# A change to a kernel

A Trainium2 kernel in raw Bass. Each change is traced through the code before it is run; then its result is given, and at the end why.

## The inputs

From the reference program:

~~~python
kernel_name = 'mk_vit_tower_d2_tok_img512_r4_e273f9'
~~~

The reference program's inputs, by name, type and shape:

~~~text
x: float32 [128, 2, 104, 104]
L0_tok_gamma: float32 [10, 104, 104]
L0_tok_beta: float32 [10, 104, 104]
L0_tok_W: float32 [128, 10, 8, 8]
L0_tok_b: float32 [128]
L0_attn_positions: float32 [256, 128]
L0_attn_scales: float32 [256]
L0_attn_values: float32 [256, 128]
L0_attn_W_out: float32 [128, 128]
L0_attn_b_out: float32 [128]
L0_ffn_weight: float32 [128, 128]
L1_ffn_router_w: float32 [64, 128]
L1_ffn_bias: float32 [64]
L1_ffn_shared_w_gate: float32 [2, 64, 128]
L1_ffn_shared_w_up: float32 [2, 64, 128]
L1_ffn_shared_w_down: float32 [2, 128, 64]
L1_ffn_w_gate: float32 [64, 64, 128]
L1_ffn_w_up: float32 [64, 64, 128]
L1_ffn_w_down: float32 [64, 128, 64]
~~~

## The kernel

This version passes the check below. Parts that the changes do not touch are left out, as marked.

~~~python
from contextlib import ExitStack
import concourse.bass as bass
from concourse import mybir
ALU = mybir.AluOpType
ACT = mybir.ActivationFunctionType
AX = mybir.AxisListType
F32 = mybir.dt.float32
BF16 = mybir.dt.bfloat16
I32 = mybir.dt.int32
U32 = mybir.dt.uint32
RMAX = bass.bass_isa.ReduceOp.max
B, CH, S, PATCH, HP = 128, 2, 104, 8, 4
NI = S // PATCH
T = NI * NI
# ... lines 15 to 17 left out
N = B * T
TG = 4
GA = -(-T // TG)
# ... lines 21 to 36 left out
NY = T * TOPK
OUTSIDE = float(2 ** 20)
BIG = 1e30
HALF = (128, T - 128)
# ... lines 41 to 43 left out
NT = -(-(TOPK * T + NE - 1) // TG) * TG
# ... lines 45 to 64 left out
def do_parts(parts, first, stop, slots, period, i, u):
    for lag, fn in parts:
# ... lines 67 to 69 left out
def pipeline(eng, first, stop, parts, slots=2, begin=None, end=None):
    longest = max(lag for lag, _ in parts)
    begin = first if begin is None else begin
    end = stop + longest if end is None else end
    stretch(eng, begin, end, first + longest + slots, stop - 1, slots,
            lambda i, u: do_parts(parts, first, stop, slots, slots, i, u))
EVERY = 2
NS = min(GSTEPS[0][1], (NQ - SUMS) // EVERY)
def weave(eng, begin, end, stop, parts, slots, start, sums, sums_stop):
    period = max(2 * EVERY, slots)
    longest = max(lag for lag, _ in parts)
    def do(i, u):
# ... lines 82 to 86 left out
        do_parts(parts, 0, stop, slots, period, i, u)
# ... lines 88 to 91 left out
def braid(eng, begin, end, late, parts, r_first, r_stop):
    nb, period = B // 2, 6
    def do(i, u):
        third, m = (u - late) % 3, (u - late) // 3
        c = 2 * m + (third == 2)
        for kind, lag, fn in parts:
            if kind == 'b':
                g = period * i + (u - lag)
                if not isinstance(g, int) or 0 <= g < nb:
                    fn(g, (u - lag) % 2, 3 * i + (u - lag) // 2)
            elif third != 1:
                g = 4 * i + (c - lag)
                if not isinstance(g, int) or r_first <= g < r_stop:
                    fn(g, (c - lag) % 4, i + (c - lag) // 4)
    longest = max([lag for kind, lag, fn in parts if kind == 'r'])
    stretch(eng, begin, end, place_of(max(r_first + longest, 4 + longest), late), min(nb, place_of(r_stop, late)),
            period, do)
def halves(fn):
    return lambda g, slot, rnd: fn(g, slot % 2, 2 * rnd + slot // 2)
def tiles_of(g, total=T):
    return min(TG, total - TG * g) if isinstance(g, int) else TG
def build(nc, io):
    def dram(name, shape):
        return nc.dram_tensor(name, shape, F32, kind="Internal").ap()
    h1d = dram("h1d", (B, T, D))
# ... lines 117 to 119 left out
    gbd = nc.dram_tensor("gbd", (18, T * D), BF16, kind="Internal").ap()
    xed = dram("xed", (ZR + 128, XW))
    out = io["out"].rearrange("b t d -> (b t) d")
    with ExitStack() as ctx:
        def sb(name, shape, dt=F32, c=ctx):
            return c.enter_context(nc.sbuf_tensor(name, shape, dt))
        def sem(name):
            return ctx.enter_context(nc.semaphore(name))
        bank = [ctx.enter_context(nc.psum_tensor(f"bank{i}", [128, 512], F32)) for i in range(4)]
# ... lines 129 to 133 left out
        before = sb("before", [128, 128])
# ... lines 135 to 140 left out
        front(nc, io, sb, bank, wide, dict(
            ident=ident, identb=identb, ones=ones, onesb=onesb, before=before, beforeb=beforeb,
            eps_ln=eps_ln, tenth=tenth, wq=wq, fscale=fscale, mur=mur), h1d, gbd, ytk)
        back(nc, io, sb, sem, bank, wide, dict(
            ident=ident, identb=identb, ones=ones, onesb=onesb, before=before, beforeb=beforeb,
            wq=wq, fscale=fscale, mur=mur, eps_ln=eps_ln), h1d, h3d, h4d, xed, ytk, out)
def front(nc, io, sb0, bank, wide, c, h1d, gbd, ytk):
# ... lines 148 to 151 left out
    with ExitStack() as ctx:
# ... lines 153 to 155 left out
        H = sb("H", [128, T * D])
# ... lines 157 to 159 left out
        gam = sb("gam", [128, T, NCTX])
        bet = sb("bet", [128, T, NCTX])
# ... lines 162 to 203 left out
        mv1 = sb("mv1", [128, T, 2])
        hmax = sb("hmax", [128, T])
        hmin = sb("hmin", [128, T])
        hstd = sb("hstd", [128, T])
# ... lines 208 to 248 left out
        def store_rows(sp):
            sp.wait_ge(s_gpart, 5)
            for i in range(3):
                rows = gbd[6 * i:6 * i + 6, :].rearrange("r (p d) -> p r d", d=D)
                for half, (p0, m) in enumerate(((0, 128), (128, T - 128))):
# ... lines 254 to 304 left out
        def statistics(v):
            count = [0]
            def link(ins):
                count[0] += 1
                ins.then_inc(s_vc, 1)
                v.wait_ge(s_vc, count[0])
# ... lines 311 to 340 left out
            v.tensor_copy(mstdT[:, :], bank[2][0:18, 0:128]).then_inc(s_mT, 1)
        def squares(a):
# ... lines 343 to 346 left out
            for i in range(4):
                a.wait_ge(s_img[i], 16)
                if i == 3:
# ... lines 350 to 352 left out
                    a.activation(gbs[0:T - 128, 1, :, :].rearrange("p a d -> p (a d)"), wide[0][0:T - 128, 2 * D:4 * D],
# ... lines 354 to 370 left out
        def row_terms(pe):
# ... lines 372 to 374 left out
            for half, (p0, n) in enumerate(((0, 128), (128, T - 128))):
# ... lines 376 to 390 left out
        def turn_moments(pe):
            pe.wait_ge(s_mstd, 4)
            pe.transpose(bank[2][0:18, 0:128], mpairs[:, :, :, :].rearrange("p i k q -> p (i k q)"), ident[:, :])\
# ... lines 394 to 438 left out
        psY = [bank[0], bank[1]]
        psT, psO = bank[2], bank[3]
        psD, psE = wide
        with nc.Block() as block:
# ... lines 443 to 503 left out
            def _(pe):
# ... lines 505 to 544 left out
                def mix(g, slot, rnd):
# ... lines 546 to 563 left out
                pipeline(pe, 0, GA, [(2, cross), (4, turn_probs), (0, conv_x), (0, conv_gb), (1, turn), (4, mix)], begin=2)
# ... lines 565 to 571 left out
            def _(a):
# ... lines 573 to 607 left out
                def probs(g, slot, rnd):
# ... lines 609 to 625 left out
                pipeline(a, 0, GA, [(2, distance), (4, copy_eT), (2, inverse), (0, copy_h0), (1, copy_xT), (3, probs),
# ... lines 627 to 630 left out
            def _(v):
# ... lines 632 to 705 left out
                count = [0]
                s_vf = s_end
                def link(ins):
                    count[0] += 1
                    ins.then_inc(s_vf, 1)
                    v.wait_ge(s_vf, count[0])
# ... lines 712 to 750 left out
def back(nc, io, sb0, sem, bank, wide, c, h1d, h3d, h4d, xed, ytk, out):
    ident, identb, ones, onesb = c["ident"], c["identb"], c["ones"], c["onesb"]
    before, beforeb, wq, fscale, mur = c["before"], c["beforeb"], c["wq"], c["fscale"], c["mur"]
    NB = B // 2
    GR = GA
# ... lines 756 to 763 left out
    def entries(engine, table, first, count, top):
        return nc.values_load_multi_w_load_instructions(
            table[0:1, bass.ds(first, count)], engines=[engine], min_val=0, max_val=top,
# ... lines 767 to 807 left out
    xqb = sb_early("xqb", [128, 4, D], BF16)
    xqT = sb_early("xqT", [128, 4, D], BF16)
    h2 = sb_early("h2", [128, 2, 4, D])
    bstc = sb_early("bstc", [128, 4, 6])
    mvc = sb_early("mvc", [128, 4, 2])
    xn = sb_early("xn", [128, 2, 4, D])
    zsum = sb_early("zsum", [128, 2, 4])
    xnT = sb_early("xnT", [128, 2, T + 1])
    e0 = sb_early("e0", [128, 2, T + 1])
    e1 = sb_early("e1", [128, 2, T + 1])
    rzb = sb_early("rzb", [128, 4])
    h3 = sb_early("h3", [128, 2, 4, D])
    bstd = sb_early("bstd", [128, TG, 6])
    mvd = sb_early("mvd", [128, TG, 2])
    rc = sb_early("rc", [128, TG])
    sdc = sb_early("sdc", [128, TG])
    x4T = sb_early("x4T", [128, TG, D])
    lo = sb_early("lo", [128, TG, NE + 2])
    lr = sb_early("lr", [128, TG, NE + 2])
    t8 = sb_early("t8", [128, TG, 8])
    top1 = sb_early("top1", [128, 2, TG])
    slotm = sb_early("slotm", [128, TG, NE])
    valid = sb_early("valid", [128, TG, NE])
    dest = sb_early("dest", [128, TG, NE])
    dk = sb_early("dk", [128, TG, 8])
    zk = sb_early("zk", [128, TG, TOPK])
    ex = sb_early("ex", [128, TG, NE])
    zz = sb_early("zz4", [128, TG])
    d6 = sb_early("d6", [128, TG, TOPK])
    e6 = sb_early("e6", [128, TG, TOPK])
    s6 = sb_early("s6", [128, TG])
    den = sb_early("den", [128, TG])
    rden = sb_early("rden", [128, TG])
    th = sb_early("th", [128, TG, 2 * F])
    sa = sb_early("sa", [128, TG, 2 * F])
    hs = sb_early("hs", [128, TG, 2 * F])
    early.close()
    xin = sb("xin", [128, ES, TG, XW])
    xini = xin[:, :, :, :].bitcast(U32)
    xeT = sb("xeT", [128, 2, TG, 128])
    the = sb("the", [128, 2, TG, F])
    ae = sb("ae", [128, TG, F])
    hh = sb("hh", [128, 2, TG, F])
    hT = sb("hT", [F, 2, TG, 128])
    yo = sb("yo", [128, ES, TG, D])
    match = sb("match", [128, TG, TOPK])
    found = sb("found", [128, TG, 2, TOPK])
    gi = sb("gi", [128, EI, TG, 2])
    idxy = sb("idxy", [128, EI, TG], I32)
    yg = sb("yg", [128, 2, TG, TOPK, D])
    h4k = sb("h4k", [128, KEPT, TG, D])
    h4s, ot = h3s, h4
    n = {}
    for name in ("s_wt", "s_ws", "s_zr", "s_c", "upto_r", "s_c2", "s_h1",
                 "mrs_r", "xq_r", "q_r", "xqb_r", "qt_done", "xqT_r", "ffn_done", "h2_r", "bnc",
                 "mvc_r", "sdb_r", "rb_r", "xn_r", "xt_done2", "xnT_r", "s_done", "e_r", "pv_done", "rzb_r", "h3_r",
                 "bnd", "mvd_r", "sdc_r", "rc_r", "x4_r", "x4t_done", "x4T_r", "lo_done", "gate_done", "up_done", "lo_r", "top_r",
                 "rep_r", "mask_r", "nl_r", "cum_done", "slot_r", "valid_r", "dest0_r", "dest_r", "taken_r",
                 "dk_r", "zk_r", "idx_r", "which_r", "goal_r", "token_r", "ex_r", "d6_r", "e6_r", "s6_r", "den_r", "rden_r", "row_r",
                 "th_r", "sa_r", "hs_r", "sh_done", "h4_r",
                 "early_v", "early_p", "late_v", "late_p", "tab_ready", "tail_z", "paced",
                 "xet_done", "xeT_r", "geu_done", "the_r", "ae_r", "hh_r", "ht_done", "hT_r", "dn_done", "match_r", "found_r", "gi_r", "idxy_r", "yo_r",
                 "h4k_in", "add1_r", "add2_r", "add3_r", "ot_r"):
        n[name] = sem(name)
    h1_in = [sem(f"h1_in{i}") for i in range(2)]
    h3_out = [sem(f"h3_out{i}") for i in range(2)]
    h3_in = [sem(f"h3_in{i}") for i in range(4)]
    h4_out = [sem(f"h4_out{i}") for i in range(2)]
    scat = [sem(f"scat{i}") for i in range(4)]
    xin_in = [sem(f"xin_in{i}") for i in range(ES)]
    yo_out = [sem(f"yo_out{i}") for i in range(ES)]
    yg_in = [sem(f"yg_in{i}") for i in range(2)]
    h4_in = [sem(f"h4_in{i}") for i in range(2)]
    ot_out = [sem(f"ot_out{i}") for i in range(2)]
    pQT = bank[0][:, 0:256].bitcast(BF16)
    pF = bank[1]
    pX = (bank[0][:, 256:256 + T], bank[2][:, 2 * T:3 * T])
    pS0, pS1 = bank[2], bank[3]
    pP, rA = wide[0][:, 0:512], wide[0][:, 512:1024]
    rB, rC = wide[1][:, 0:512], wide[1][:, 512:1024]
    LATE = 5
    FILLED = 3
    WHOLE = (0, place_of(GA, LATE) + 1, LATE)
    CUT = place_of(GSTEPS[0][1], LATE) + 1
    eT_ = (bank[0], bank[2])
    eG = (bank[1], bank[3])
    eH = (wide[0][:, 0:512], wide[0][:, 512:1024])
    eO = (wide[1][:, 0:512], wide[1][:, 512:1024])
    SP, PE = mybir.EngineType.SP, mybir.EngineType.PE
    with nc.Block() as block:
        @block.gpsimd
        def _(p):
            p.memset(h1s[:, :, :, :], 0.0).then_inc(n["s_h1"], 1)
            p.memset(zrow[:, :], 0.0).then_inc(n["s_c"], 1)
            p.tensor_tensor(uptob[:, :], beforeb[:, :], identb[:, :], ALU.add).then_inc(n["upto_r"], 1)
            p.iota(jki[:, :], [[1, TG * TOPK]], base=-int(OUTSIDE), channel_multiplier=0)
            p.memset(lo[:, :, :], BIG)
            p.memset(taken[:, :], 0.0)
            p.memset(col[:, :], 0.0)
            p.iota(eiota[:, :], [[0, 2]], base=0, channel_multiplier=1)
            p.iota(tokeni[:, :], [[0, 1]], base=0, channel_multiplier=NY)
            p.iota(firsti[:, :], [[CR, NE]], base=1, channel_multiplier=0)
            p.iota(iiota[:, :], [[128, M0]], base=0, channel_multiplier=0).then_inc(n["s_c"], 1)
            def scatter(g, slot, rnd):
                nj = tiles_of(g)
                p.wait_ge(n["row_r"], g + 1)
                p.wait_ge(n["goal_r"], g + 1)
                p.wait_ge(n["idx_r"], g + 1)
                p.nop(nofuse=True)
                for j in range(nj):
                    for k in range(TOPK):
                        p.indirect_dma_start(
                            xed[:, :], bass.IndirectOffsetOnAxis(ap=idxs[:, slot, j, k:k + 1], axis=0),
                            xr[:, slot, j, :], None, bounds_check=ZR - 1, oob_is_err=False).then_inc(scat[slot], 16)
                        after(p, n["paced"], TOPK * TG * g + TOPK * j + k)
                        p.nop(nofuse=True)
                        p.memset(pace[:, :], 0.0).then_inc(n["paced"], 1)
            def spread(q, slot, rnd):
                p.wait_ge(n["idxy_r"], q + 1)
                p.wait_ge(n["yo_r"], q + 1)
                p.nop(nofuse=True)
                for j in range(TG):
                    p.indirect_dma_start(
                        ytk[:, :], bass.IndirectOffsetOnAxis(ap=idxy[:, slot, j:j + 1], axis=0),
                        yo[:, slot % ES, j, :], None, bounds_check=128 * NY - 1, oob_is_err=False)\
                        .then_inc(yo_out[slot % ES], 16)
                    after(p, n["paced"], TOPK * T + TG * q + j)
                    p.nop(nofuse=True)
                    p.memset(pace[:, :], 0.0).then_inc(n["paced"], 1)
            pipeline(p, 0, GR, [(0, scatter)], 4)
            pipeline(p, 0, NQ, [(0, spread)], EI)
        @block.sync
        def _(sp):
            def load_h1(g, slot, rnd):
                after(sp, n["h2_r"], g - 1)
                src = h1d[bass.ds(2 * g, 2), :, :].rearrange("b t d -> t b d")
                sp.dma_start(h1s[:, slot, 0:4:2, :], src[0:HALF[0]]).then_inc(h1_in[slot], 16)
                sp.dma_start(h1s[0:HALF[1], slot, 1:4:2, :], src[HALF[0]:T]).then_inc(h1_in[slot], 16)
            def store_h3(g, slot, rnd):
                sp.wait_ge(n["h3_r"], g + 1)
                dst = h3d[bass.ds(2 * T * g, 2 * T), :].rearrange("(b t) d -> t b d", t=T)
                sp.dma_start(dst[0:HALF[0]], h3[:, slot, 0:4:2, :]).then_inc(h3_out[slot], 16)
                sp.dma_start(dst[HALF[0]:T], h3[0:HALF[1], slot, 1:4:2, :]).then_inc(h3_out[slot], 16)
            sp.wait_ge(n["s_h1"], 1)
            def load_h3(g, slot, rnd):
                nj = tiles_of(g)
                last = 3 * (slot // 2) + 2 + slot % 2
                for p in range(2):
                    stored = 3 * rnd + (last - p) // 2 + 1
                    sp.wait_ge(h3_out[p], 32 * (min(stored, NB // 2) if isinstance(stored, int) else stored))
                after(sp, n["h4_r"], g - 3)
                sp.dma_start(h3s[:, slot, 0:nj, :],
                             h3d[bass.ds(TG * 128 * g, nj * 128), :].rearrange("(p j) d -> p j d", p=128))\
# ... lines 961 to 976 left out
            braid(sp, 2, place_of(GR + 2, LATE) + 1, LATE,
                  [('b', 0, load_h1), ('b', 2, load_weights), ('b', 3, store_h3), ('r', 3, halves(store_h4)), ('r', 0, load_h3)], 0, GR)
# ... lines 979 to 1017 left out
            scattered_up_to(GR)
            pipeline(sp, 0, NQ, rows, ES, begin=Q0, end=SUMS)
            spread_up_to(QS)
            sp.wait_ge(h4_out[0], 16 * (-(-GR // 2)))
            sp.wait_ge(h4_out[1], 16 * (GR // 2))
# ... lines 1023 to 1027 left out
            pipeline(sp, 0, GR, move_sums, begin=NS, end=C1)
            spread_up_to(NQ)
            for s in range(C1, GR + 2):
                if s < GR:
                    load_y(s, s % 2, s // 2, s < C1 + KEPT)
                store_out(s - 2, s % 2, (s - 2) // 2)
            sp.wait_ge(ot_out[0], 16 * (-(-GR // 2)))
            sp.wait_ge(ot_out[1], 16 * (GR // 2))
        @block.tensor
        def _(pe):
            def turn_q(g, slot, rnd):
# ... lines 1039 to 1043 left out
            def ffn(g, slot, rnd):
# ... lines 1045 to 1049 left out
            def turn_x(g, slot, rnd):
                pe.wait_ge(n["xn_r"], g + 1)
                after(pe, n["xnT_r"], g)
                for i in range(2):
                    for h, m in enumerate(HALF):
                        last = pe.transpose(pX[i][:, 128 * h:128 * h + m],
                                            xn[0:m, slot, 2 * i + h, :], ident[0:m, 0:m])
                last.then_inc(n["xt_done2"], 1)
            def scores(g, slot, rnd):
                pe.wait_ge(n["xnT_r"], g + 1)
                after(pe, n["e_r"], 2 * g)
                for i in range(2):
                    for h, m in enumerate(HALF):
                        dst = (pS0, pS1)[h][0:m, T * i:T * i + T]
                        last = pe.matmul(dst, xnT[:, i, 128 * h:128 * h + m], xnT[:, i, 0:T], start=True, stop=True)
                last.then_inc(n["s_done"], 1)
            def mix(g, slot, rnd):
                pe.wait_ge(n["e_r"], 2 * g + 2)
                after(pe, n["h3_r"], g)
                for i in range(2):
                    for h, m in enumerate(HALF):
                        parts = list(zip((e0, e1), HALF, (0, 1)))
                        for e, m2, h2_ in parts:
# ... lines 1073 to 1094 left out
            def shared_up(g, slot, rnd):
# ... lines 1096 to 1098 left out
                          start=True, stop=True).then_inc(n["up_done"], 1)
            def count(g, slot, rnd):
                nj = tiles_of(g)
                pe.wait_ge(n["upto_r"], 1)
                pe.wait_ge(n["mask_r"], g + 1)
                pe.wait_ge(n["lo_r"], g + 1)
                for j in range(nj):
                    dst = rB[:, 256 + j * NE:256 + (j + 1) * NE]
                    for i in range(nj):
                        pe.matmul(dst, uptob[:, :] if i < j else beforeb[:, :], mask[:, i, :],
                                  start=(i == 0), stop=(i == nj - 1))
                for i in range(nj):
                    last = pe.matmul(rB[:, 0:NE], onesb[:, :], mask[:, i, :], start=(i == 0), stop=(i == nj - 1))
                last.then_inc(n["cum_done"], 1)
            def shared_down(g, slot, rnd):
                pe.wait_ge(n["hs_r"], g + 1)
                for j in range(tiles_of(g)):
                    last = pe.matmul(rA[:, j * D:(j + 1) * D], hs[:, j, :], sdt[:, :], start=True, stop=True)
                last.then_inc(n["sh_done"], 1)
            def turn_e(q, slot, rnd):
                pe.wait_ge(xin_in[slot], 64 * (rnd + 1))
                after(pe, n["xeT_r"], q - 1)
                for j in range(TG):
                    last = pe.transpose(eT_[slot % 2][:, j * 128:(j + 1) * 128], xin[:, slot, j, 0:D], ident[:, :])
                last.then_inc(n["xet_done"], 1)
            def up(q, slot, rnd):
                experts = entries(PE, texp, TG * q, TG, NE - 1)
                pe.wait_ge(n["xeT_r"], q + 1)
                after(pe, n["hh_r"], q - 1)
                pe.nop(nofuse=True)
                for j, e in enumerate(experts):
                    last = pe.matmul(eG[slot % 2][:, j * 128:(j + 1) * 128], xeT[:, slot % 2, j, :],
                                     wgu[:, bass.ds(e, 1), :].rearrange("p o f -> p (o f)"), start=True, stop=True)
                last.then_inc(n["geu_done"], 1)
            def turn_hh(q, slot, rnd):
                pe.wait_ge(n["hh_r"], q + 1)
                after(pe, n["hT_r"], q - 1)
                pe.nop(nofuse=True)
                for j in range(TG):
                    last = pe.transpose(eH[slot % 2][0:F, j * 128:(j + 1) * 128], hh[:, slot % 2, j, :], ident[:, :])
                last.then_inc(n["ht_done"], 1)
            def down(q, slot, rnd):
                experts = entries(PE, texp, TG * q, TG, NE - 1)
                pe.wait_ge(n["hT_r"], q + 1)
                after(pe, n["yo_r"], q - 1)
                pe.nop(nofuse=True)
                for j, e in enumerate(experts):
                    last = pe.matmul(eO[slot % 2][:, j * D:(j + 1) * D], hT[:, slot % 2, j, :],
                                     wdt[:, bass.ds(e, 1), :].rearrange("p o f -> p (o f)"), start=True, stop=True)
                last.then_inc(n["dn_done"], 1)
            def lists_early():
                pe.wait_ge(n["early_v"], 1)
                pe.transpose(rB[0:NE, 0:128], taken1[:, :], ident[:, :]).then_inc(n["early_p"], 1)
                pe.wait_ge(n["early_v"], 2)
                pe.matmul(rB[0:NE + 1, 128:129], before[0:NE, 0:NE + 1], col[0:NE, 2:3], start=True, stop=True)\
                    .then_inc(n["early_p"], 1)
                for step, src in ((3, oh), (4, itin)):
                    pe.wait_ge(n["early_v"], step)
                    for i, w in enumerate(range(0, M0, 512)):
                        m = min(512, M0 - w)
                        last = pe.matmul((rA, rC)[i][:, 0:m], ones[0:NE + 1, :], src[:, w:w + m],
                                         start=True, stop=True)
                    last.then_inc(n["early_p"], 1)
            def lists_late():
                pe.wait_ge(n["late_v"], 1)
                pe.transpose(rB[0:NE, 0:128], taken[:, :], ident[:, :]).then_inc(n["late_p"], 1)
                pe.wait_ge(n["late_v"], 2)
                pe.matmul(rB[0:NE + 1, 128:131], before[0:NE, 0:NE + 1], col[0:NE, 16:19], start=True, stop=True)
                pe.matmul(rB[0:NE + 1, 132:135], ones[0:NE, 0:NE + 1], col[0:NE, 16:19], start=True, stop=True)
                pe.matmul(rB[0:1, 192:192 + NE], col[0:NE, 13:14], ident[0:NE, 0:NE], start=True, stop=True)\
                    .then_inc(n["late_p"], 1)
                m = NT - M0
                for part in range(3):
                    pe.wait_ge(n["late_v"], 3 + part)
# ... lines 1173 to 1180 stand in the diff
            lists_late()
            pe.wait_ge(n["tab_ready"], 2)
            pe.wait_ge(n["s_wt"], 32 * NE)
            pipeline(pe, 0, NQ, [(0, turn_e), (1, up), (3, down), (2, turn_hh)], ES)
        @block.scalar
        def _(a):
            def copy_q(g, slot, rnd):
                a.wait_ge(n["qt_done"], g + 1)
                after(a, n["ffn_done"], g)
                a.activation(xqT[:, :, :].rearrange("p j d -> p (j d)"), pQT, ACT.Copy)\
                    .then_inc(n["xqT_r"], 1)
            def copy_x(g, slot, rnd):
                a.wait_ge(n["xt_done2"], g + 1)
                after(a, n["s_done"], g)
                for i in range(2):
                    last = a.activation(xnT[:, i, 0:T], pX[i], ACT.Copy)
                last.then_inc(n["xnT_r"], 1)
            def expo(g, slot, rnd):
                a.wait_ge(n["s_done"], g + 1)
                after(a, n["pv_done"], g)
                after(a, n["rzb_r"], g - 1)
                for h, (e, ps, m) in enumerate(((e0, pS0, HALF[0]), (e1, pS1, HALF[1]))):
                    for i in range(2):
                        last = a.activation(e[0:m, i, 0:T], ps[0:m, T * i:T * i + T], ACT.Exp, scale=SCALE,
                                            accum_out=zsum[0:m, slot, 2 * i + h:2 * i + h + 1])
                    last.then_inc(n["e_r"], 1)
            def norm_q(g, slot, rnd):
                a.wait_ge(h1_in[slot], 32 * (rnd + 1))
                a.activation(mrs[:, slot, :], mur[:, bass.ds(2 * g, 2), :, :].rearrange("p i h m -> p (i h m)"), ACT.Copy)\
                    .then_inc(n["mrs_r"], 1)
                a.wait_ge(n["mrs_r"], g + 1)
                after(a, n["xqb_r"], g)
                for j in range(4):
                    last = a.activation(xq[:, j, :], h1s[:, slot, j, :], ACT.Identity, scale=mrs[:, slot, 2 * j:2 * j + 1],
                                        bias=mrs[:, slot, 2 * j + 1:2 * j + 2])
                last.then_inc(n["xq_r"], 1)
            def root_x(g, slot, rnd):
                a.wait_ge(n["mvc_r"], g + 1)
                after(a, n["rb_r"], g)
                a.activation(sdb[:, :], mvc[:, :, 1], ACT.Sqrt, bias=c["eps_ln"][:, :]).then_inc(n["sdb_r"], 1)
            def root_r(g, slot, rnd):
                nj = tiles_of(g)
                a.wait_ge(n["mvd_r"], g + 1)
                after(a, n["rc_r"], g)
                a.activation(sdc[:, 0:nj], mvd[:, 0:nj, 1], ACT.Sqrt, bias=c["eps_ln"][:, :]).then_inc(n["sdc_r"], 1)
            def copy_x4(g, slot, rnd):
                nj = tiles_of(g)
                a.wait_ge(n["x4t_done"], g + 1)
                after(a, n["up_done"], g)
                a.activation(x4T[:, 0:nj, :].rearrange("p j d -> p (j d)"), rA[:, 0:nj * 128], ACT.Copy)\
                    .then_inc(n["x4T_r"], 1)
            def tanh(g, slot, rnd):
                nj = tiles_of(g)
                a.wait_ge(n["gate_done"], g + 1)
                after(a, n["sa_r"], g)
                a.activation(th[:, 0:nj, :], rC[:, 0:nj * 128].rearrange("p (j f) -> p j f", j=nj),
                             ACT.Tanh, scale=0.5).then_inc(n["th_r"], 1)
            def probs(g, slot, rnd):
                a.wait_ge(n["nl_r"], g + 1)
                after(a, n["den_r"], g)
                for j in range(tiles_of(g)):
                    last = a.activation(ex[:, j, :], lo[:, j, 0:NE], ACT.Exp, bias=top1[:, slot % 2, j:j + 1],
                                        accum_out=zz[:, j:j + 1])
                last.then_inc(n["ex_r"], 1)
                a.wait_ge(n["d6_r"], g + 1)
                after(a, n["row_r"], g)
                a.activation(e6[:, 0:tiles_of(g), :], d6[:, 0:tiles_of(g), :], ACT.Exp).then_inc(n["e6_r"], 1)
            def copy_xe(q, slot, rnd):
                a.wait_ge(n["xet_done"], q + 1)
                after(a, n["geu_done"], q - 1)
                a.activation(xeT[:, slot % 2, :, :].rearrange("p j d -> p (j d)"), eT_[slot % 2][:, :], ACT.Copy)\
                    .then_inc(n["xeT_r"], 1)
            def tanh_e(q, slot, rnd):
                a.wait_ge(n["geu_done"], q + 1)
                after(a, n["ae_r"], q - 1)
                a.activation(the[:, slot % 2, :, :], eG[slot % 2][:, :].rearrange("p (j f) -> p j f", j=TG)[:, :, 0:F],
                             ACT.Tanh, scale=0.5).then_inc(n["the_r"], 1)
            def copy_y(q, slot, rnd):
                a.wait_ge(n["dn_done"], q + 1)
                a.wait_ge(n["gi_r"], q + 1)
                if not isinstance(q, int) or q >= ES:
                    a.wait_ge(yo_out[slot % ES], 16 * TG * (2 * rnd + slot // ES))
                for j in range(TG):
# ... lines 1264 to 1271 stand in the diff
            def stats(src, dst6, dst2, nj, done6, done2, g):
                for j in range(nj):
                    last = v.bn_stats(dst6[:, j, :], src[:, j, :])
                last.then_inc(n[done6], 1)
                v.wait_ge(n[done6], g + 1)
                v.nop(nofuse=True)
                for j in range(nj):
                    last = v.bn_aggr(dst2[:, j, :], dst6[:, j, :])
                last.then_inc(n[done2], 1)
                v.wait_ge(n[done2], g + 1)
            def root_x(g, slot, rnd):
                v.wait_ge(n["sdb_r"], g + 1)
                v.reciprocal(rb[:, :], sdb[:, :]).then_inc(n["rb_r"], 1)
                v.wait_ge(n["rb_r"], g + 1)
            def quant(g, slot, rnd):
                v.wait_ge(n["xq_r"], g + 1)
                v.tensor_scalar(xq[:, :, :], xq[:, :, :], FP8_MAX, -FP8_MAX, ALU.min, ALU.max).then_inc(n["q_r"], 1)
                v.wait_ge(n["q_r"], 4 * g + 1)
                v.tensor_scalar(qmag[:, :, :].bitcast(I32), xq[:, :, :].bitcast(I32), 0x7F800000, None,
                                ALU.bitwise_and).then_inc(n["q_r"], 1)
                v.wait_ge(n["q_r"], 4 * g + 2)
                v.tensor_scalar(qmag[:, :, :], qmag[:, :, :], MINEXP, ROUND, ALU.max, ALU.mult).then_inc(n["q_r"], 1)
                v.wait_ge(n["q_r"], 4 * g + 3)
                v.tensor_tensor(xq[:, :, :], xq[:, :, :], qmag[:, :, :], ALU.add).then_inc(n["q_r"], 1)
                v.wait_ge(n["q_r"], 4 * g + 4)
                after(v, n["qt_done"], g)
                v.tensor_tensor(xqb[:, :, :], xq[:, :, :], qmag[:, :, :], ALU.subtract).then_inc(n["xqb_r"], 1)
            def ffn_out(g, slot, rnd):
                v.wait_ge(n["ffn_done"], g + 1)
                after(v, n["h3_r"], g - 1)
                after(v, n["xn_r"], g)
                v.scalar_tensor_tensor(h2[:, slot, :, :], pF[:, :].rearrange("p (j d) -> p j d", j=4),
                                       fscale[:, 1:2], h1s[:, slot, :, :], ALU.mult, ALU.add).then_inc(n["h2_r"], 1)
                v.wait_ge(n["h2_r"], g + 1)
                stats(h2[:, slot, :, :], bstc, mvc, 4, "bnc", "mvc_r", g)
            def norm_x(g, slot, rnd):
                after(v, n["pv_done"], g - 1)
                for j in range(4):
                    last = v.tensor_scalar(xn[:, slot, j, :], h2[:, slot, j, :], mvc[:, j, 0:1], rb[:, j:j + 1],
                                           ALU.subtract, ALU.mult)
                last.then_inc(n["xn_r"], 1)
            def attn_out(g, slot, rnd):
                v.wait_ge(n["pv_done"], g + 1)
                if not isinstance(g, int) or g >= 2:
                    v.wait_ge(h3_out[slot], 32 * rnd)
                for h, m in enumerate(HALF):
                    last = v.reciprocal(rzb[0:m, h:4:2], zsum[0:m, slot, h:4:2])
                last.then_inc(n["rzb_r"], 1)
                v.wait_ge(n["rzb_r"], g + 1)
                for i in range(2):
                    for h, m in enumerate(HALF):
                        j = 2 * i + h
                        last = v.scalar_tensor_tensor(h3[0:m, slot, j, :], pP[0:m, 256 * i + D * h:256 * i + D * h + D],
                                                      rzb[0:m, j:j + 1], h2[0:m, slot, j, :], ALU.mult, ALU.add)
                last.then_inc(n["h3_r"], 1)
            def stats_r(g, slot, rnd):
                v.wait_ge(h3_in[slot], 16 * (rnd + 1))
                after(v, n["x4_r"], g)
                stats(h3s[:, slot, :, :], bstd, mvd, tiles_of(g), "bnd", "mvd_r", g)
            def root_r(g, slot, rnd):
                nj = tiles_of(g)
                v.wait_ge(n["sdc_r"], g + 1)
                v.reciprocal(rc[:, 0:nj], sdc[:, 0:nj]).then_inc(n["rc_r"], 1)
                v.wait_ge(n["rc_r"], g + 1)
            def norm(g, slot, rnd):
                nj = tiles_of(g)
                scattered(g, slot, rnd)
                for j in range(nj):
                    last = v.tensor_scalar(xr[:, slot, j, 0:D], h3s[:, slot, j, :], mvd[:, j, 0:1], rc[:, j:j + 1],
                                           ALU.subtract, ALU.mult)
                last.then_inc(n["x4_r"], 1)
            def scattered(g, slot, rnd):
                if not isinstance(g, int) or g >= 4:
                    v.wait_ge(scat[slot], 16 * TOPK * TG * rnd)
            def choose(g, slot, rnd):
# ... lines 1347 to 1367 left out
            def silu_gate(g, slot, rnd):
# ... lines 1369 to 1374 left out
            def silu_up(g, slot, rnd):
# ... lines 1376 to 1435 left out
            def link_to(name):
                count = [0]
                def link(ins):
                    count[0] += 1
                    ins.then_inc(n[name], 1)
                    v.wait_ge(n[name], count[0])
# ... lines 1442 to 1463 left out
            def counted(ready, done):
                v.wait_ge(n["taken_r"], GR)
                v.wait_ge(n["h4_r"], GR)
# ... lines 1467 to 1486 left out
                        if dst is texp:
                            link(v.tensor_copy(texpb[:, w:w + m], (rA, rC)[i][:, 0:m]))
                        link(v.tensor_copy(dst[:, w:w + m], (rA, rC)[i][0:1, 0:m]))
                    v.nop(nofuse=True).then_inc(n["early_v"], 1)
                v.nop(nofuse=True).then_inc(n["tab_ready"], 1)
            def tables_late():
                m = NT - M0
                link(v.tensor_copy(it[:, 0:m], iiota[:, 0:m]))
                link(v.tensor_scalar(it[:, 0:m], it[:, 0:m], 128.0 * M0, None, ALU.add))
                counted("late_v", "late_p")
                link(v.tensor_tensor(col[0:C, 13:14], col[0:C, 5:6], col[0:C, 7:8], ALU.add))
                link(v.tensor_scalar(coli[:, 0:1], col[0:C, 7:8], 127.0, None, ALU.add))
                link(v.tensor_scalar(coli[:, 1:2], coli[:, 0:1], 7, None, ALU.logical_shift_right))
                link(v.tensor_copy(col[0:C, 9:10], coli[:, 1:2]))
                link(v.tensor_tensor(col[0:C, 10:11], col[0:C, 9:10], col[0:C, 1:2], ALU.is_gt))
                link(v.tensor_tensor(col[0:C, 11:12], col[0:C, 9:10], col[0:C, 1:2], ALU.subtract))
                link(v.tensor_tensor(col[0:C, 11:12], col[0:C, 11:12], col[0:C, 10:11], ALU.subtract))
                link(v.tensor_scalar(col[0:C, 16:17], col[0:C, 1:2], 128.0, None, ALU.mult))
                link(v.tensor_scalar(col[0:C, 17:19], col[0:C, 10:12], 128.0, None, ALU.mult))
                v.nop(nofuse=True).then_inc(n["late_v"], 1)
                v.wait_ge(n["late_p"], 2)
                link(v.tensor_copy(col[:, 20:23], rB[0:C + 1, 128:131]))
                link(v.tensor_copy(col[:, 24:27], rB[0:C + 1, 132:135]))
                link(v.tensor_scalar(col[:, 24:25], col[:, 24:25], 128.0 * M0, None, ALU.max))
                link(v.tensor_tensor(col[:, 25:26], col[:, 24:25], col[:, 25:26], ALU.add))
                link(v.tensor_tensor(col[:, 21:23], col[:, 21:23], col[:, 24:26], ALU.add))
                link(v.tensor_tensor(col[:, 28:31], col[:, 20:23], col[:, 16:19], ALU.add))
                link(v.tensor_tensor(col[0:C, 2:3], col[0:C, 5:6], col[0:C, 20:21], ALU.subtract))
                link(v.tensor_tensor(col[0:C, 6:7], col[0:C, 5:6], col[0:C, 16:17], ALU.add))
                link(v.tensor_tensor(col[0:C, 3:4], col[0:C, 6:7], col[0:C, 21:22], ALU.subtract))
                link(v.tensor_tensor(col[0:C, 6:7], col[0:C, 6:7], col[0:C, 17:18], ALU.add))
                link(v.tensor_tensor(col[0:C, 4:5], col[0:C, 6:7], col[0:C, 22:23], ALU.subtract))
                for part in range(3):
                    if part:
                        v.wait_ge(n["late_p"], 2 + part)
                    rows_of(m, col[:, 20 + part:21 + part], col[:, 28 + part:29 + part], col[:, 2 + part:3 + part],
                            part == 2).then_inc(n["late_v"], 1)
                    v.wait_ge(n["late_v"], 3 + part)
                v.wait_ge(n["late_p"], 5)
                link(v.tensor_copy(texp[:, M0:NT], rA[0:1, 0:m]))
                link(v.tensor_copy(texpb[:, M0:NT], rA[:, 0:m]))
                link(v.tensor_copy(tin[:, M0:NT], rC[0:1, 0:m]))
                link(v.tensor_copy(ttail[:, :], rB[0:1, 192:192 + NE]))
                v.nop(nofuse=True).then_inc(n["tab_ready"], 1)
            def pick(q, slot, rnd):
                v.wait_ge(xin_in[slot % ES], 64 * (2 * rnd + slot // ES + 1))
                after(v, n["found_r"], q)
                v.tensor_tensor(match[:, :, :], xini[:, slot % ES, :, XI + 2:XG],
                                texpb[:, bass.ds(TG * q, TG)].unsqueeze(2).to_broadcast([128, TG, TOPK]), ALU.is_equal)\
                    .then_inc(n["match_r"], 1)
                v.wait_ge(n["match_r"], q + 1)
                after(v, n["gi_r"], q)
                v.tensor_tensor(found[:, :, :, :], xin[:, slot % ES, :, XG:XW].rearrange("p j (a k) -> p j a k", a=2),
                                match[:, :, :].unsqueeze(2).to_broadcast([128, TG, 2, TOPK]), ALU.mult).then_inc(n["found_r"], 1)
                v.wait_ge(n["found_r"], q + 1)
                after(v, n["yo_r"], q - EI + 1)
                v.tensor_reduce(gi[:, slot, :, :], found[:, :, :, :], AX.X, ALU.add).then_inc(n["gi_r"], 1)
                v.wait_ge(n["gi_r"], q + 1)
                if not isinstance(q, int) or q >= EI:
                    v.wait_ge(yo_out[slot % ES], 16 * TG * (2 * rnd + slot // ES - 1))
                v.tensor_scalar(idxy[:, slot, :], gi[:, slot, :, 1], OUTSIDE, None, ALU.add).then_inc(n["idxy_r"], 1)
            def act_e(q, slot, rnd):
                half = slot % 2
                gu = eG[half][:, :].rearrange("p (j f) -> p j f", j=TG)
                v.wait_ge(n["the_r"], q + 1)
                after(v, n["hh_r"], q)
                v.scalar_tensor_tensor(ae[:, :, :], the[:, half, :, :], 1.0, gu[:, :, 0:F], ALU.add, ALU.mult)\
                    .then_inc(n["ae_r"], 1)
                v.wait_ge(n["ae_r"], q + 1)
                after(v, n["ht_done"], q - 1)
                v.tensor_tensor(hh[:, half, :, :], ae[:, :, :], gu[:, :, F:2 * F], ALU.mult).then_inc(n["hh_r"], 1)
            def copy_hT(q, slot, rnd):
                v.wait_ge(n["ht_done"], q + 1)
# ... lines 1560 to 1567 stand in the diff
            braid(v, FILLED, CUT, LATE, order, 0, GR)
            v.wait_ge(n["taken_r"], C1)
            link(v.tensor_copy(taken1[:, :], taken[:, :]))
            braid(v, CUT, WHOLE[1], LATE, order, 0, GR)
            tables_early()
            tables_late()
            def add_up(g, slot, rnd):
                nj = tiles_of(g)
                y = yg[:, slot, 0:nj, :, :]
                kept = isinstance(g, int) and C1 <= g < C1 + KEPT
                own = h4k[:, g - C1, 0:nj, :] if kept else h4s[:, slot, 0:nj, :]
                v.wait_ge(yg_in[slot], 16 * (rnd + 1))
                for j in range(nj):
                    last = v.tensor_tensor(y[:, j, 0:3, :], y[:, j, 0:3, :], y[:, j, 3:6, :], ALU.add)
                last.then_inc(n["add1_r"], 1)
                v.wait_ge(n["add1_r"], g + 1)
                v.tensor_tensor(y[:, :, 0, :], y[:, :, 0, :], y[:, :, 1, :], ALU.add).then_inc(n["add2_r"], 1)
                if kept:
                    v.wait_ge(n["h4k_in"], 16)
                else:
                    loads = rnd + 1
                    if isinstance(g, int) and g >= C1 + KEPT:
                        loads -= len(range(C1 + (slot - C1) % 2, C1 + KEPT, 2))
                    v.wait_ge(h4_in[slot], 16 * loads)
                v.tensor_tensor(y[:, :, 2, :], y[:, :, 2, :], own, ALU.add).then_inc(n["add3_r"], 1)
                v.wait_ge(n["add2_r"], g + 1)
                v.wait_ge(n["add3_r"], g + 1)
                if not isinstance(g, int) or g >= 2:
                    v.wait_ge(ot_out[slot], 16 * rnd)
                v.tensor_tensor(ot[:, slot, 0:nj, :], y[:, :, 0, :], y[:, :, 2, :], ALU.add).then_inc(n["ot_r"], 1)
            hidden = [(1, act_e), (2, copy_hT), (0, pick)]
            pipeline(v, 0, NQ, hidden, EI, end=SUMS - 1)
            weave(v, SUMS - 1, NQ + 2, NQ, hidden, EI, SUMS - 1, [(0, add_up)], NS)
            pipeline(v, 0, GR, [(0, add_up)], begin=NS, end=C1)
            for g in range(C1, GR):
                add_up(g, g % 2, g // 2)
def lay_out(a):
    import numpy as np
    x = np.ascontiguousarray(a["x"])
    padded = np.zeros((B, CH, S + 2 * HP, S + 2 * HP), x.dtype)
    padded[:, :, HP:HP + S, HP:HP + S] = x
    own = x.reshape(B, CH, NI, PATCH, NI, PATCH).transpose(2, 4, 1, 3, 5, 0).reshape(NI, NI, K, B)
    off = padded.reshape(B, CH, NI + 1, PATCH, NI + 1, PATCH).transpose(2, 4, 1, 3, 5, 0).reshape(NI + 1, NI + 1, K, B)
    col = np.stack([own, off[1:, :NI], off[1:, 1:], off[:NI, :NI], off[:NI, 1:]], axis=2)
    col = col.reshape(T, NCTX, K, B).transpose(2, 0, 1, 3)
    def by_position(m):
        m = np.asarray(m).reshape(NCTX, CH, NI, PATCH, NI, PATCH)
        return m.transpose(1, 3, 5, 2, 4, 0).reshape(K, T, NCTX)
    wg, wu = np.asarray(a["L1_ffn_w_gate"]), np.asarray(a["L1_ffn_w_up"])
    sg, su = np.asarray(a["L1_ffn_shared_w_gate"]), np.asarray(a["L1_ffn_shared_w_up"])
    sd = np.asarray(a["L1_ffn_shared_w_down"])
    return {
        "ximg": x.reshape(B, CH * S * S),
        "xcol": col,
        "w5": np.asarray(a["L0_tok_W"]).reshape(D, NCTX, K).transpose(2, 1, 0),
        "gam": by_position(a["L0_tok_gamma"]),
        "bet": by_position(a["L0_tok_beta"]),
        "tokb": np.asarray(a["L0_tok_b"]).reshape(1, D),
        "post": np.asarray(a["L0_attn_positions"]).T,
        "scales": np.asarray(a["L0_attn_scales"]),
        "valt": np.asarray(a["L0_attn_values"]).T,
        "wot": np.asarray(a["L0_attn_W_out"]).T,
        "bout": np.asarray(a["L0_attn_b_out"]).reshape(1, D),
        "wffn": np.asarray(a["L0_ffn_weight"]),
        "rwt": np.asarray(a["L1_ffn_router_w"]).T,
        "rbias": np.asarray(a["L1_ffn_bias"]).reshape(1, NE),
        "sgu": np.concatenate([sg.reshape(2 * F, D), su.reshape(2 * F, D)]).T,
        "sdt": sd.transpose(0, 2, 1).reshape(2 * F, D),
        "wgu": np.concatenate([wg, wu], axis=1).transpose(2, 0, 1),
        "wdt": np.asarray(a["L1_ffn_w_down"]).transpose(2, 0, 1),
    }
def kernel(**inputs):
    import numpy as _np
# ... lines 1641 to 1647 left out
    io["out"] = nc.dram_tensor("out_tokens", (B, T, D), F32, kind="ExternalOutput").ap()
# ... lines 1649 to 1651 left out
~~~

## The check

Each version is built for the chip and then run in the instruction-level simulator with its race detector on. The run must end, and the outputs must be finite and agree with the reference within bounds. A version can fail by a data race, a semaphore race, a deadlock, NaN or inf, wrong values, a read of memory that it has not written, or a refusal by the build. The simulator fills memory that was never written with NaN and refuses most reads of bytes that still belong to an earlier tile.

## Change 1, to the kernel above

~~~diff
--- before.py
+++ after.py
@@ -1173,8 +1173,8 @@
                     pe.matmul(rA[:, 0:m], ones[0:NE + 1, :], oh[:, 0:m], start=(part == 0), stop=(part == 2))
                     pe.matmul(rC[0:1, 0:m], ones[0:NE + 1, 0:1], itin[:, 0:m], start=(part == 0), stop=(part == 2))\
                         .then_inc(n["late_p"], 1)
-            parts = [('r', 1, halves(shared_up)), ('b', 0, turn_q), ('b', 0, ffn), ('b', 1, turn_x),
-                               ('b', 1, scores), ('r', 1, halves(count)), ('r', 1, halves(shared_down)), ('b', 1, mix),
+            parts = [('r', 1, halves(shared_up)), ('b', 1, turn_x), ('b', 0, turn_q), ('b', 1, scores),
+                               ('b', 0, ffn), ('r', 1, halves(count)), ('r', 1, halves(shared_down)), ('b', 1, mix),
                                ('r', 0, turn_r), ('r', 0, halves(route))]
             braid(pe, *WHOLE, parts, 0, GR)
             lists_early()
@@ -1264,8 +1264,8 @@
                     last = a.activation(yo[:, slot % ES, j, :], eO[slot % 2][:, j * D:(j + 1) * D], ACT.Copy,
                                         scale=gi[:, slot, j, 0:1])
                 last.then_inc(n["yo_r"], 1)
-            braid(a, 0, WHOLE[1], LATE, [('r', 1, halves(tanh)), ('b', 0, norm_q), ('b', 1, root_x), ('r', 0, root_r), ('b', 0, copy_q),
-                              ('b', 1, copy_x), ('r', 1, probs), ('b', 1, expo), ('r', 0, halves(copy_x4))], 0, GR)
+            braid(a, 0, WHOLE[1], LATE, [('b', 1, root_x), ('r', 1, halves(tanh)), ('b', 0, norm_q), ('b', 1, copy_x), ('r', 0, root_r),
+                              ('b', 0, copy_q), ('r', 1, probs), ('b', 1, expo), ('r', 0, halves(copy_x4))], 0, GR)
             pipeline(a, 0, NQ, [(0, copy_xe), (1, tanh_e), (3, copy_y)], EI)
         @block.vector
         def _(v):
@@ -1560,8 +1560,8 @@
                 after(v, n["dn_done"], q - 1)
                 v.tensor_copy(hT[:, slot % 2, :, :].rearrange("p j d -> p (j d)"), eH[slot % 2][0:F, :])\
                     .then_inc(n["hT_r"], 1)
-            order = [('b', 1, ffn_out), ('r', 1, halves(silu_gate)), ('b', 0, quant), ('r', 0, stats_r), ('b', 1, root_x),
-                     ('r', 0, root_r), ('b', 1, norm_x), ('b', 2, attn_out), ('r', 1, choose), ('r', 1, halves(silu_up)),
+            order = [('b', 1, ffn_out), ('b', 1, root_x), ('b', 1, norm_x), ('r', 1, halves(silu_gate)), ('b', 2, attn_out),
+                     ('b', 0, quant), ('r', 0, stats_r), ('r', 0, root_r), ('r', 1, choose), ('r', 1, halves(silu_up)),
                      ('r', 1, place), ('r', 1, denominator), ('r', 0, norm), ('r', 1, shared_out)]
             braid(v, 0, FILLED, LATE, order, 0, GR)
             constants()
~~~

### Trace

1. The hunks.
- Hunk 1, TensorE: the 'b' order goes from turn_q(0), ffn(0), turn_x(1), scores(1) to turn_x(1), turn_q(0), scores(1), ffn(0). It touches bank[0] (`pQT`, `pX[0]`), bank[2] (`pX[1]`, `pS0`), bank[3] and bank[1].
- Hunk 2, ScalarE: `root_x`(1) moves first, and `copy_x`(1) moves ahead of `root_r` and `copy_q`(0).
- Hunk 3, VectorE: `root_x` and `norm_x` follow `ffn_out` directly. `attn_out`(2) moves ahead of `quant`, `stats_r` and `root_r`.
- No lag, wait, count or operand changes.

2. Can the new orders wait in a cycle? At place u=5, TensorE runs turn_x(4), turn_q(5), scores(4), ffn(5), mix(4). ScalarE runs root_x(4), norm_q(5), copy_x(4), copy_q(5), expo(4). VectorE runs ffn_out(4), root_x(4), norm_x(4), attn_out(3), quant(5).
- The chain is ffn_out(4), which needs ffn(4) from u=4, then root_x on ScalarE and on VectorE, norm_x, turn_x(4), copy_x(4) and scores(4).
- attn_out(3) needs mix(3) from u=4, and `h3_out[1]` ≥ 32 from store_h3(1).
- quant(5) needs norm_q(5), whose `load_h1`(5) waits `h2_r` ≥ 4, given at u=4.
- ScalarE `tanh` precedes `silu_gate` in dependency and needs only the previous step's gate.
- At u=0 and u=1 the lagged parts drop out by `0 <= g`. At u=64 only the lagged parts of 63 remain.
- The 'r' parts keep their relative order on each engine, and the waits of `turn_q` and `ffn` are left out. The printed waits form no cycle.

3. Bank 0 holds `pQT = bank[0][:, 0:256]` and `pX[0] = bank[0][:, 256:425]` (T = 169), both on all four quadrants. The Trainium skill, "PSUM — Partial Sum Buffer", states that two engines on one bank × quadrant collide even at disjoint columns, so each TensorE write needs an order against each ScalarE read.
- Old order: turn_q(g), then ffn(g), which consumes the `xqT` written by copy_q(g), then turn_x(g-1). So copy_q(g) finished before turn_x wrote. scores(g-1) waited `xnT_r` ≥ g, so copy_x(g-1) finished before turn_q(g+1). The four accesses alternated strictly.
- New order at u=1: turn_x(0) writes `pX[0]` and increments `xt_done2` to 1. ScalarE passes `a.wait_ge(n["xt_done2"], g + 1)` and reads `pX[0]` in `a.activation(xnT[:, i, 0:T], pX[i], ACT.Copy)`. TensorE goes on to turn_q(1), which writes `pQT` in the same bank.

4. Is turn_q(1) ordered against copy_x(0)?
- copy_x(0) before turn_q(1) would need a TensorE wait on `xnT_r` ≥ 1. The printed wait of that value is in scores(0), which now comes after turn_q(1). turn_x(0) has only `after(pe, n["xnT_r"], g)` with g = 0.
- Through VectorE: quant(1) increments `xqb_r` after `xq_r` ≥ 2 from norm_q(1), and norm_q(1) sits before copy_x(0) on ScalarE. It carries no knowledge of copy_x(0).
- The waits of `turn_q` are left out. In the passing order, however, copy_x(g-1) came after copy_q(g) on ScalarE, and copy_q(g) waits `qt_done` ≥ g+1. A wait in turn_q(g) for copy_x(g-1) would have deadlocked there, so no such wait exists.
- In the other direction, copy_x(0) waits `xt_done2` ≥ 1 and `s_done` ≥ 0. The ScalarE instruction that waits `qt_done` ≥ 2 is copy_q(1), now placed after copy_x(0).
- Neither order holds. The same pair recurs at u=5 (copy_x(4), turn_q(5)) and up to u=63 (copy_x(62), turn_q(63)). This is a TensorE write against a ScalarE read in bank 0 with nothing between them. The overlap is also likely in time, since both are released shortly after norm_x.

5. Bank 2: copy_x(g) reads `pX[1]`, and scores(g) writes `pS0` only after `xnT_r` ≥ g+1. turn_x(g) follows mix(g-1), which waited `e_r` ≥ 2g, so expo has finished reading. Both directions are covered.

6. copy_q(g) against turn_x(g) in bank 0: ffn(g) at place g precedes turn_x(g) at place g+1. This is the dependence used in step 3.

7. `pP` and `rA` lie in different 512-column banks of `wide[0]`. attn_out(g-2) moves earlier and keeps `pv_done` and `h3_out`. mix keeps `after(pe, n["h3_r"], g)`.

8. `pF` (bank 1): ffn(g) now follows turn_x(g-1), which waited `xn_r` ≥ g. That increment comes after ffn_out(g-1) waited on its own `h2_r`, so the read is complete.

9. `mvc`, `rb` and `sdb`: `stats` ends with a wait on `mvc_r`, and root_x waits `rb_r` ≥ g+1 before norm_x. `after(v, n["xn_r"], g)` guards the next overwrite. `zsum` slots keep `after(a, n["rzb_r"], g - 1)`. These hold.

10. No deadlock shows in the printed waits, and the SBUF moves close. The unordered pair in step 4 exists on every schedule from u=1. Its columns are disjoint, so the fault is a bank conflict and not an overlap of bytes. The forecast is a race report on bank[0] between turn_q(g) and copy_x(g-1).

Verdict before the run: it fails with a data race (chance of passing: 12 in 100).

### Result

The version failed with a data race.

~~~text
PsumBankConflict: PSUM bank conflict (core 0): PE WRITE(bank0) and the earlier Activation READ(bank0) both use PSUM bank 0, partitions 0-31, and nothing orders them: the earlier instruction is Activation instruction #673 and engine PE is only synchronized with Activation instructions through #672.
Prior Instruction I-10317 : ACT Activation wait:S[xt_done2]>=1 out=[dt.float32@xnT_set:[[340, 128], [1, 169]]] in=[dt.float32@bank0_set+256:[[512, 128], [1, 169]], 0, 1, 0] func=ActivationFunctionType.Copy 
Current Instruction I-7081 :  PE Matmult wait:S[xqT_r]>=1 out=[dt.bfloat16@bank0_set:[[1024, 128], [1, 128]]] in=[dt.bfloat16@identb_set:[[128, 128], [1, 128]], dt.bfloat16@xqb_set:[[512, 128], [1, 128]]] start_tensor_calc=True stop_tensor_calc=True is_transpose=True tile_size=(128, 128) tile_position=(0, 0) 
~~~

## Trying a fix

Step 4 found this pair: Activation #673 (I-10317) is copy_x(0), reading bank0+256 after `xt_done2` >= 1. PE's I-7081 is turn_q(1), waiting `xqT_r` >= 1 while synchronized only through #672. turn_q(g) must itself wait for copy_x(g-1).

~~~diff
--- before.py
+++ after.py
@@ -1037,4 +1037,5 @@
         def _(pe):
             def turn_q(g, slot, rnd):
+                after(pe, n["xnT_r"], g)
                 pe.wait_ge(n["xqb_r"], g + 1)
                 after(pe, n["xqT_r"], g)
~~~

The guard makes turn_q(g) wait for `xnT_r` >= g, the completion of copy_x(g-1), on every place from u=1 to u=63. turn_x(g-1) precedes it on TensorE, and copy_x(g-1) precedes copy_q(g) on ScalarE, so no wait cycle appears. copy_x(g) stays ordered after the guard through turn_x(g). The remaining risk is a second conflict in the left-out router parts that relied on the old order; the printed guards make that unlikely. Chance of passing: 87 in 100.

The patched version passed the check.

The run confirms that waiting for `xnT_r` >= g in `turn_q` is enough, with no cycle; it was not run on a chip. The patch cures the fault. The overlap of `turn_q`(g) with `copy_x`(g-1) that it rules out is the conflict itself. Placing `scores` ahead of `turn_q` would bring that wait too, at the cost of part of hunk 1. That I-7081 is `turn_q`(1) fits its operands `identb` and `xqb`, its write to bank 0 and the line `after(pe, n["xqT_r"], g)` that the patch shows. The transposes of `turn_q` and the body of `after` are left out.

## Why change 1 failed

The Trainium skill, "PSUM — Partial Sum Buffer", gives the rule: two engines on one bank × quadrant need an order, even at disjoint columns. Before the change, `scores`(g-1) waited for `copy_x`(g-1) ahead of `turn_q`(g+1), and `copy_x`(g-1) came after `copy_q`(g).

On a chip (not run), an overlap in time raises `PSUM_COLLISION` with status 1004, and colliding reads mostly return wrong data.

The trace in hindsight. The forecast was right, by the right cause. Steps 3 and 4 decided it. Step 2 has slips that do not touch the verdict. At u=1 the lag-1 'b' parts do run with g = 0, and among the 'b' parts of TensorE, ScalarE and VectorE that it lists only `attn_out` drops out. At u=64 `attn_out`(62) also runs. `tanh` waits on `after(a, n["sa_r"], g)` as well as on `gate_done`.

Step 4 inferred from the passing order that `turn_q` holds no wait on `copy_x`(g-1), because its lines are left out. The message bears this out. Its remark on overlap in time was a guess, not run.

Steps 2, 3 and 6 rested on left-out lines of `turn_q` and `ffn`; step 8 follows from printed waits. The patched version keeps all three new orders and adds one wait, so in the simulator they bring no deadlock and no second fault.

To carry over. When stages are reordered on engines that keep two buffers in one PSUM bank, list each TensorE write and each ScalarE or VectorE access of that bank. For each pair from two different engines that share a quadrant, ScalarE against VectorE included, find the waits that order it in the new order, since disjoint columns give no protection.
